# A change to a kernel

A Trainium2 kernel in Tile. Each change is traced through the code before it is run; then its result is given, and at the end why.

## The inputs

From the reference program:

~~~python
kernel_name = 'mk_gnn_resnorm_d1_gnn_r8_2b60a8'
~~~

The reference program's inputs, by name, type and shape:

~~~text
x: float32 [1250, 512]
src: int32 [40000]
dst: int32 [40000]
edge_attr_3: float32 [40000, 3]
edge_weight: float32 [40000]
L0_gnn_W1: float32 [128, 128]
L0_gnn_b1: float32 [128]
L0_gnn_W2: float32 [20, 384]
L0_gnn_b2: float32 [384]
L0_gnn_W3: float32 [128, 384]
L0_gnn_b3: float32 [384]
L0_gnn_U: float32 [128, 128]
L0_gnn_V: float32 [128, 128]
L0_gnn_Wu1: float32 [256, 128]
L0_gnn_bu1: float32 [128]
L0_gnn_Wu2: float32 [128, 384]
L0_gnn_bu2: float32 [384]
~~~

## The kernel

This version passes the check below. Parts that the changes do not touch are left out, as marked.

~~~python
import itertools
import math
from contextlib import ExitStack
import numpy as np
import concourse.bass as bass
import concourse.tile as tile
from concourse import mybir
from concourse._compat import with_exitstack
F32 = mybir.dt.float32
F16 = mybir.dt.float16
BF16 = mybir.dt.bfloat16
F32R = mybir.dt.float32r
# ... lines 13 to 16 left out
PSUM = bass.MemoryType.PSUM
P = 128
# ... lines 19 to 31 left out
CPG = 4
# ... lines 33 to 35 left out
GSPAN = CPG * SHARE
# ... lines 37 to 41 left out
REC = 8
GROUP = 4
# ... lines 44 to 71 left out
):
    nc = tc.nc
    n_nodes, width = x.shape
    n_edges = src.shape[0]
    NB = -(-n_nodes // P)
    tail = n_nodes - (NB - 1) * P
    NCH = -(-n_edges // CHUNK)
    NGR = -(-NCH // CPG)
    NCP = NGR * CPG
# ... lines 81 to 84 left out
    sh.n_nodes, sh.width, sh.n_edges, sh.NB, sh.tail = n_nodes, width, n_edges, NB, tail
# ... lines 86 to 94 left out
    front = front_scope.enter_context(tc.tile_pool(name="front", bufs=1))
# ... lines 96 to 108 left out
    def numbers(shape, pattern, base, step, name):
        t = const.tile(shape, F32, name=name)
        nc.gpsimd.iota(
            t, pattern=pattern, base=base, channel_multiplier=step,
# ... lines 113 to 123 left out
    sh.nodes = const.tile([P, NB * width], F32, name="nodes")
    sh.xt = sh.nodes.rearrange("p (b f) -> p b f", f=width)
# ... lines 126 to 129 left out
    assert all(0 <= inside - (SHARE * c - MARGIN) < WIN for c in range(full, NCP))
# ... lines 131 to 136 left out
    size = CPG * (V + 2 * C)
    sh.more = const.tile([P, 3 * size], F32, name="more")
    sh.rooms = [
        t[:, k * size : (k + 1) * size].rearrange("p (t f) -> p t f", t=CPG)
# ... lines 141 to 147 left out
    load_all_nodes(nc.scalar, slice(V, width))
# ... lines 149 to 192 left out
    sh.basis = const.tile([P, TPC * CPG, FEAT], F32, name="basis")
    nc.gpsimd.memset(sh.basis[:, :, N_RBF:], 0.0)
    nc.gpsimd.memset(sh.basis[:, :, N_RBF], 1.0)
    sh.node_x = const.tile([P, width], F32, name="node_x")
    nc.gpsimd.memset(sh.node_x, 0.0)
    sh.ones, sh.ident, sh.lane, sh.part, sh.half_n = ones, ident, lane, part, half_n
    sh.carried = fields.tile([P, NGR, TPC * CPG, CARRY], F32, name="carried")
    sh.attr, sh.local = sh.carried[:, :, :, :3], sh.carried[:, :, :, 3]
    sh.weight = fields.tile([P, NGR, TPC * CPG], F32, name="weight")
    sh.src_i = fields.tile([P, NGR, TPC * CPG], I32, name="src_i")
    sh.src_f = fields.tile([P, NGR, TPC * CPG], F32, name="src_f")
    sh.table1 = tc.dram_tile([NB * P, V + 2 * C], F32, name="table1")
    sh.table2 = tc.dram_tile([NB * P, width], F32, name="table2")
    def by_tile(ps, t, col, per, to, bufs=2):
# ... lines 207 to 210 left out
        nc.scalar.copy(
            to.rearrange("p g (i j) -> p i g j", i=TPC),
            tp[:, :, :NCP].rearrange("p i (g j) -> p i g j", j=CPG),
# ... lines 214 to 217 left out
    def turn_s(blocks):
# ... lines 219 to 223 left out
        nc.scalar.copy(s_t[:, :n], tp[:, :n])
        return s_t[:, :n]
    def inner_layer(s_t, blocks):
        step = blocks[1] - blocks[0]
        hp = ps_front.tile([C, 4 * P], F32, name="pp", bufs=4)[:, : len(blocks) * P]
        nc.tensor.matmul(hp, sh.w1_sb, s_t, start=True, stop=True)
        nc.scalar.activation(
            by_block[:, blocks[0] : blocks[-1] + 1 : step, :],
# ... lines 232 to 255 left out
    assert NB == 10
# ... lines 257 to 286 left out
    ends = front.tile([NCP, 2], F32)
    nc.vector.tensor_reduce(ends[:, 0:1], local_r, AX.X, ALU.min)
    make_rows((2,))
    inner_layer(next_s, (5, 6, 7, 8))
    nc.vector.tensor_reduce(ends[:, 1:2], local_r, AX.X, ALU.max)
    misses = front.tile([NCP, 1], F32)
    nc.vector.tensor_scalar(ends[:, 1:2], ends[:, 1:2], float(WIN - 1), None, op0=ALU.is_gt)
    nc.vector.scalar_tensor_tensor(
        misses, ends[:, 0:1], 0.0, ends[:, 1:2], op0=ALU.is_lt, op1=ALU.max
# ... lines 296 to 331 left out
def load_nodes(engine, sh, to, first, end, cols, at=0):
# ... lines 333 to 372 left out
def second_table(tc, sh):
    nc = tc.nc
    NB, width, x1, ident = sh.NB, sh.width, sh.x1, sh.ident
    with tc.tile_pool(name="upd1", bufs=1) as one, tc.tile_pool(
        name="upd2", bufs=1
    ) as two, tc.tile_pool(name="ps_upd", bufs=1, space=PSUM) as ps_upd:
        vu = one.tile([P, NB, V], F32)
        vv = one.tile([P, NB, V], F32)
        s_t, length = (
            sh.more[:, first : first + NB * P].rearrange("p (b n) -> p b n", b=NB)
            for first in (NB * width, NB * (width + P))
        )
        for b in range(NB):
# ... lines 386 to 390 left out
            nc.scalar.copy(s_t[:, b, :], tp[:, 3, :])
# ... lines 392 to 399 left out
            nc.scalar.copy(vu[:, b, :], vu_p.rearrange("p i c -> p (i c)"))
# ... lines 401 to 406 left out
            nc.scalar.copy(vv[:, b, :], vv_flat)
# ... lines 408 to 413 left out
        for b in range(NB):
# ... lines 415 to 430 left out
            row = two.tile([P, width], F32)
# ... lines 432 to 459 left out
def first_table(tc, sh):
    nc = tc.nc
    NB = sh.NB
    with tc.tile_pool(name="node1", bufs=1) as one, tc.tile_pool(
        name="node2", bufs=2
    ) as two, tc.tile_pool(name="ps_node", bufs=2, space=PSUM) as ps_node:
# ... lines 466 to 482 left out
def table_row(nc, sh, pp, b, row):
    nc.scalar.copy(row[:, V:], pp[:, C:])
# ... lines 485 to 490 left out
def windowed(tc, sh):
    nc = tc.nc
    NB, NGR, NCH, width = sh.NB, sh.NGR, sh.NCH, sh.width
# ... lines 494 to 496 left out
    BANK = 512
    EPG = TPC * CPG
    CASTS = 2
    FADES = 4
    assert NP == PARTS * LOW and P == 2 * GSPAN and WIN == 2 * SHARE and NGR == 2 * NB
    assert NB * width == 2 * CPG * (V + 2 * C)
    assert LOW == 2 * P and PARTS * REACH <= BANK and sh.n_nodes + MARGIN <= NP
    def lanes(g, i, j):
        c = g * CPG + j
# ... lines 506 to 510 left out
    NT = len(batches)
    def tiles(g, i):
        return [j for j in range(CPG) if lanes(g, i, j)]
# ... lines 514 to 521 left out
    def group_rows(g):
        return max(j + 1 for j in range(CPG) if lanes(g, 0, j)) * WIN
    def last_tile(g, j):
        return max(i for i in range(TPC) if lanes(g, i, j))
    resid = tc.dram_tile([NP, width], F32, name="resid")
    spilled = tc.dram_tile([(NB + 2) * P, width], F32, name="spilled")
    counts = sh.counts
    by_group = counts.rearrange("s (p h) n -> s h p n", h=2)
    with tc.tile_pool(name="msg", bufs=4) as pool, tc.tile_pool(
        name="rbf", bufs=1
    ) as rbf, tc.manual_schedule(), ExitStack() as banks:
        number = sh.number
        turn = pool.tile([P, 2, EPG, N_RBF], F32, name="turn", bufs=1)
        upper, lower = (
            pool.tile([P, NB, width], F32R, name=name, bufs=1) for name in ("upper", "lower")
# ... lines 537 to 569 left out
        def split_sources(step):
            if step == 0:
# ... lines 572 to 589 left out
        sums = {1: pool.tile([P, width], F32, name="sums_1", bufs=2)}
        def work():
            return ps_work.tile([P, BANK], F32, name="work")
# ... lines 593 to 596 left out
        def gather(t, behind=None):
            g, i = batches[t]
            rows_t = next(rooms)
            for j in tiles(g, i):
                n = lanes(g, i, j)
                got = nc.gpsimd.indirect_dma_start(
# ... lines 603 to 605 left out
                    in_offset=bass.IndirectOffsetOnAxis(
                        ap=sh.src_i[:n, g, i * CPG + j : i * CPG + j + 1], axis=0
# ... lines 608 to 637 left out
        def spare_columns(links):
            spare = links[:, PARTS * REACH :]
            assert N_RBF + FADES * EPG <= BANK - PARTS * REACH
            nc.scalar.copy(spare[:, :N_RBF], sh.half_n)
            halves.append(spare[:, :N_RBF])
            return spare[:, N_RBF : N_RBF + FADES * EPG]
        def bring_fades(g):
            n = min(FADES, NGR - g) * EPG
            nc.scalar.copy(fades_at[:, :n], fade[:, g * EPG : g * EPG + n])
# ... lines 647 to 654 left out
        def carry(g):
            nc.scalar.copy(basis[:, :, N_RBF + 1 : N_RBF + 1 + CARRY], sh.carried[:, g])
        def turn_basis(g):
            tp = work()
            for i in range(TPC):
                nc.tensor.transpose(
                    tp[:, i * P : (i + 1) * P],
                    basis[:, i * CPG : (i + 1) * CPG, :].rearrange("p t f -> p (t f)"), ident,
                )
            turned[g] = pool.tile([P, TPC, P], F32, name="basis_t", bufs=2)
            nc.scalar.copy(turned[g].rearrange("p i e -> p (i e)"), tp)
# ... lines 666 to 671 left out
        def make_hot(t):
            hots[t] = pool.tile([P, CPG, WIN], F32, name="hot", bufs=2)
            spread[t] = pool.tile([P, CPG, 3, WIN], F32, name="spread", bufs=2)
            clear_rest(t, hots[t])
            clear_rest(t, spread[t])
            for js, n, m in runs(*batches[t]):
                shape = [m, n, WIN]
                nc.vector.tensor_tensor(
                    hots[t][:m, js, :],
                    lane[:m, None, :WIN].to_broadcast(shape),
                    eb[:m, js, V + 3 : V + 4].to_broadcast(shape),
                    op=ALU.is_equal,
                )
        def make_spread(t):
            for js, n, m in runs(*batches[t]):
                shape = [m, n, 3, WIN]
                nc.vector.tensor_mul(
                    spread[t][:m, js],
                    hots[t][:m, js, None, :].to_broadcast(shape),
                    eb[:m, js, V : V + 3, None].to_broadcast(shape),
                )
        def distances(t):
            g, i = batches[t]
            onehots[t] = pool.tile([P, CPG, P], F16, name="one", bufs=3)
            for j in tiles(g, i):
                e = g * EPG + i * CPG + j
# ... lines 698 to 700 left out
        def mark_sources(t):
            g, i = batches[t]
            for j in tiles(g, i):
                e = g * EPG + i * CPG + j
# ... lines 705 to 708 left out
        def edge_factors(t):
            g, i = batches[t]
            for j in tiles(g, i):
                rows = slice(j * FEAT, j * FEAT + N_RBF + 1 + CARRY)
                made = nc.tensor.matmul(
                    eb[:, j, : V + CARRY], turned[g][rows, i, :], sh.w2_sb[rows, :],
# ... lines 715 to 717 left out
        def messages(t):
# ... lines 719 to 721 left out
            for js, n, m in runs(g, i):
                nc.vector.tensor_mul(msg[:m, js, V:], msg[:m, js, V:], eb[:m, js, C:V])
            make_spread(t)
            for js, n, m in runs(g, i):
                nc.vector.tensor_mul(
                    msg[:m, js, :V].rearrange("p t (k c) -> p t k c", k=3),
                    msg[:m, js, :V].rearrange("p t (k c) -> p t k c", k=3),
                    eb[:m, js, None, :C].to_broadcast([m, n, 3, C]),
# ... lines 730 to 732 left out
        def make_pair(t):
            g, i = batches[t]
            pair = pool.tile([P, CPG, PARTS * WIN], F16, name="pair", bufs=2)
            for js, n, m in runs(g, i):
                e = g * EPG + i * CPG + js.start
# ... lines 738 to 747 left out
        def add_messages(t):
            g, i = batches[t]
            if i == 0:
                aggs[g] = ps_sum.tile([P, width], F32, name="agg")
            agg, msg, js = aggs[g], msgs.pop(t), tiles(g, i)
            for j in js:
                nc.tensor.matmul(
                    agg[j * WIN : (j + 1) * WIN, :], hots[t][:, j, :],
                    msg[:, j, :width], start=(i == 0), stop=False, skip_group_check=True,
                )
            for c in range(3):
                for j in js:
                    nc.tensor.matmul(
                        agg[j * WIN : (j + 1) * WIN, c * C : (c + 1) * C],
                        spread[t][:, j, c, :], msg[:, j, width:],
# ... lines 763 to 765 left out
        def count_links(t):
# ... lines 767 to 769 left out
            adj, one, pair, js = adjs[g], onehots.pop(t), pairs.pop(t), tiles(g, i)
            to = adj[:, : PARTS * REACH].rearrange("s (p n) -> s p n", n=REACH)
# ... lines 772 to 785 left out
        def close_group(g):
            agg, rows = aggs.pop(g), group_rows(g)
            if g % 2 == 0:
                assert rows == P
                sums[g] = pool.tile([P, width], F32, name="sums_0", bufs=1)
                nc.scalar.copy(sums[g], agg)
            else:
                if rows < KEPT:
                    assert rows == P - WIN
                    nc.vector.memset(sums[g][rows:KEPT, :], 0.0)
                own = min(rows, KEPT)
                nc.scalar.copy(sums[g][:own, :], agg[:own, :])
            adj = links(g)
            if g + 1 < NGR:
                passed[g + 1] = pool.tile([P, PARTS, REACH - GSPAN], F32, name="passed", bufs=1)
                nc.scalar.copy(passed[g + 1], adj[:, :, GSPAN:])
            high = pool.tile([P, PARTS, GSPAN], F32, name="high", bufs=1)
            nc.scalar.activation(
                high, adj[:, :, :GSPAN], AF.Identity, scale=1.0 / PACK, bias=magic[:, 0:1]
            )
            nc.scalar.activation(kept(g, 1), high, AF.Identity, bias=magic[:, 1:2])
            if g % 2 and g + 2 < NGR:
                assert rows == P
                sums[g + 2] = pool.tile([P, width], F32, name="sums_1", bufs=2)
                nc.scalar.copy(sums[g + 2][P - WIN :, :], agg[P - WIN :, :])
# ... lines 811 to 824 left out
        def sum_block(b, k):
            if k == 0:
                blks[b] = (
                    work() if b < NB - 1 else ps_sum.tile([P, BANK], F32, name="begun")
# ... lines 829 to 833 left out
        def fetch_nodes(b):
            rows = sh.n_nodes + MARGIN - b * P
            nc.gpsimd.memset(node_x[rows // 32 * 32 :, :], 0.0)
            load_nodes(nc.sync, sh, node_x[:, None, :], b, b + 1, slice(0, width), b)
# ... lines 838 to 850 left out
        def keep_part(b, k):
            rows = slice(k * QUARTER, (k + 1) * QUARTER)
            after_factors(nc.sync.dma_start(
                resid[b * P + rows.start : b * P + rows.stop, :], sh.h_t[rows, :width]
            ))
        def take_block(b):
            blk, xb = blks.pop(b), node_x
            x1 = pool.tile([P, width], F32, name="x1", bufs=2)
# ... lines 859 to 865 left out
        def keep_rest(b):
            both = sh.h_t[:, :width]
# ... lines 868 to 874 left out
        def turn_nodes(b):
            tp = work() if b < NB - 1 else ps_sum.tile([P, width], F32, name="agg")
# ... lines 877 to 881 left out
            nc.scalar.copy(x_t.rearrange("p i n -> p (i n)"), tp)
            upd[b] = [x_t]
        def times_u(b):
            x_t = upd[b][0]
            vu_p = work() if b < NB - 1 else ps_sum.tile([P, BANK], F32, name="adj")
# ... lines 887 to 893 left out
        def keep_vu(b):
            vu = pool.tile([P, V], F32, name="vu", bufs=1)
            nc.scalar.copy(vu, upd[b][1])
            upd[b][1] = vu
        def times_uv(b):
            x_t = upd[b][0]
            vv_p = work() if b < NB - 1 else ps_sum.tile([P, BANK], F32, name="begun")
# ... lines 901 to 907 left out
            if b < NB - 1:
                vv = pool.tile([P, V], F32, name="vv", bufs=1)
                nc.scalar.copy(vv, vv_p[:, :V])
# ... lines 911 to 927 left out
                nc.tensor.transpose(tp[:, :P], square, ident)
            else:
                over_parts(tp[:, :P], square, True)
            upd[b].append(tp)
        def ready_root():
            nc.scalar.activation(rooted, quarter, AF.Sqrt)
        def root(b):
            tp = upd[b].pop()
            n_t = pool.tile([C, P], F32, name="n_t", bufs=1)
            nc.scalar.activation(n_t, tp[:, :P], AF.Sqrt)
            upd[b].append(n_t)
        def hidden(b):
            x_t, vu, vv, n_t = upd[b]
            hp = work()
            nc.tensor.matmul(hp[:, :P], sh.wu1_sb[:, 0, :], n_t, start=True, stop=False)
            nc.tensor.matmul(hp[:, :P], sh.wu1_sb[:, 1, :], x_t[:, 3, :], start=False, stop=True)
            upd[b] = [hp, vu, vv]
        def curve(b):
            hp = upd[b][0]
            h_t = pool.tile([C, P], F32, name="h_t", bufs=1)
            nc.scalar.activation(h_t, hp[:, :P], AF.Silu, bias=sh.bu1_sb)
            if b == NB - 1:
                keep_vu(b)
            upd[b] = upd[b][1:] + [h_t]
        def layer(out, h_t, h, stop):
            bias = sh.bias[:, V + h * C : V + (h + 1) * C]
            nc.tensor.matmul(out, sh.ones_r, bias, start=True, stop=False)
            nc.tensor.matmul(out, h_t, sh.wu2_sb[:, h, :], start=False, stop=stop)
        def factors(b):
            vu, vv, h_t = upd[b]
            sp = work()
            if b == NB - 1:
                nc.tensor.matmul(sp[:, : 2 * C], sh.ones_r, sh.bias[:, V:], start=True, stop=False)
                nc.tensor.matmul(
                    sp[:, : 2 * C], h_t, sh.wu2_sb.rearrange("p h c -> p (h c)"),
                    start=False, stop=True,
                )
                upd[b] = [vu, vv, sp[:, C : 2 * C], sp[:, :C]]
                return
            layer(sp[:, :C], h_t, 0, True)
            s1 = pool.tile([P, C], F32, name="s1", bufs=1)
            nc.scalar.copy(s1, sp[:, :C])
            upd[b].append(s1)
        def scale_row(b):
            vu, vv, h_t, s1 = upd[b]
            row = x1s[b][:, :V]
            nc.vector.tensor_mul(
                row.rearrange("p (c k) -> p c k", k=3),
                vu.rearrange("p (c k) -> p c k", k=3),
                s1[:, :, None].to_broadcast([P, C, 3]),
            )
        def dot_row(b):
            vu, vv, h_t, s1 = upd[b]
            prod = pool.tile([P, V], F32, name="square", bufs=1)
            nc.vector.tensor_mul(prod, x1s[b][:, :V], vv)
            upd[b] = [h_t, prod]
        def end_row(b):
            h_t, prod = upd.pop(b)
            s = x1s[b][:, V:]
            if b == NB - 1:
                for to in upper[:, b, V:], s:
                    nc.vector.tensor_add(to, prod, h_t)
                part_row(b, 1)
                ended.append(
                    nc.vector.tensor_sub(lower[:, b, V:], s, upper[:, b, V:].bitcast(F32))
                )
                return
            sp = work()
            if b in by_vector:
                layer(sp[:, :C], h_t, 1, True)
                nc.vector.tensor_add(s, prod, sp[:, :C])
                return
            layer(sp[:, :C], h_t, 1, False)
            over_parts(sp[:, :C], prod, False)
            nc.scalar.copy(x1s[b][:, V:], sp[:, :C])
        def part_row(b, k):
            cols = slice(0, width if b < NB - 1 else V)
            to = upper[:, b, cols]
            if k == 0:
                nc.scalar.copy(to, x1s[b][:, cols])
# ... lines 1008 to 1024 stand in the diff
        def rows_from(ap, first, n):
            return ap[first * P : (first + n) * P, :].rearrange("(n p) f -> p n f", p=P)
        def load_begun(first):
            n = min(5, len(chains) - first)
            to = five_rows()
            nc.sync.dma_start(to[:, :n, :], rows_from(spilled, first, n))
            for k in range(n):
                partial.setdefault(row_order[first + k][0], []).append(to[:, k, :])
        def load_rest(first):
            n = min(5, NB - 1 - first)
            to = five_rows()
            nc.sync.dma_start(to[:, :n, :], rows_from(resid, first, n))
            for k in range(n):
                b = first + k
                rest[b] = to[:, k, :]
        def add_begun(bs):
            for b in bs:
                for part in partial.pop(b):
                    behind_rows(nc.gpsimd.tensor_add(rest[b], rest[b], part))
        def behind_rows(made):
            if ended:
                tc.add_manual_dep(
                    made.ins, ended[0].ins.name, sync,
                    reason="so that DVE ends the last rows with no other engine at its ports",
                )
        casts = {}
        def cast_counts(copy, name, bufs, size, blocks):
            to = pool.tile([P, size, P], F32R, name=name, bufs=bufs)
            n = 0
            for begin, end, b, wide in blocks:
                m = (end - begin) * wide
                view = counts[:, begin:end, b * P : (b + wide) * P]
                if wide > 1:
                    assert end == begin + 1
                    view = view.rearrange("s a (b n) -> s (a b) n", n=P)
                cast = copy(to[:, n : n + m, :], view)
                behind_rows(cast)
                for k in range(m):
                    casts[(begin, b + k) if wide > 1 else (begin + k, b)] = to[:, n + k, :]
                n += m
        def products(acc, b, first, end, start, stop):
            for a in range(first, end):
                for k, rows in enumerate((upper, lower)):
                    nc.tensor.matmul(
                        acc, casts[a, b], rows[:, a, :],
                        start=(start and a == first and k == 0),
                        stop=(stop and a == end - 1 and k == 1),
                    )
        begun, partial = {}, {}
        def begin_out(chain, a):
            b, begin, end = chain
            if a == begin:
                accs[b] = ps_sum.tile([P, BANK], F32, name="begun")
            products(accs[b], b, a, a + 1, a == begin, a == end - 1)
            if a == end - 1:
                to = pool.tile([P, width], F32, name="begun", bufs=1)
                nc.scalar.copy(to, accs.pop(b))
                n = row_order.index(chain)
                nc.sync.dma_start(spilled[n * P : (n + 1) * P, :], to)
        def add_out(b, first, end):
            new = b not in accs
            if new:
                accs[b] = accumulator(b)
            products(accs[b], b, first, end, new, end == NB)
        ending = {}
        def end_out(b):
            row = rest.pop(b)
            nc.vector.tensor_add(row, row, accs.pop(b))
            stats = pool.tile([P, 6], F32, name="stats")
            nc.vector.bn_stats(stats, row)
            moments = pool.tile([P, 2], F32, name="moments")
            nc.vector.bn_aggr(moments, stats)
            scale = pool.tile([P, 2], F32, name="scale")
            nc.scalar.activation(scale[:, 0:1], moments[:, 1:2], AF.Sqrt, bias=eps)
            nc.scalar.activation(scale[:, 1:2], moments[:, 0:1], AF.Identity, scale=-1.0)
            ending[b] = row, scale, moments[:, 0:1]
        def norm_out(b, engine=None):
            row, scale, mean = ending.pop(b)
            nc.vector.reciprocal(scale[:, 0:1], scale[:, 0:1])
            if engine is None:
# ... lines 1105 to 1118 left out
        last_step = {}
        for t, (g, _) in enumerate(batches):
            last_step[g] = t
        first, early, late, dve, mid = {}, {}, {}, {}, {}
        def at(when, step, rank, fn, *args):
            when.setdefault(step, []).append((rank, fn, args))
        for g in range(NGR):
            end = last_step[g] + 1
            at(early, end, 0, close_group, g)
            at(dve, end, 5, low_counts, g)
        for t in range(NT):
            if t + 1 < NT:
                at(first, t, 9, distances, t + 1)
                at(early, t, 5, mark_sources, t + 1)
        for g in range(1, NGR, 2):
            base, n = 4 * g - 4, min(2, NGR - g)
            at(dve, max(0, base - 3), 4, make_turns, g, n, 0)
            at(dve, max(0, base - 2), 5, make_turns, g, n, 1)
            at(dve, base - 1 if base else 1, 6, make_turns, g, n, 2)
            at(dve, base + 1, 7, make_turns, g, n, 3)
            at(dve, base + 2, 5, make_basis, g)
            at(early, base + 2, 7, carry, g)
            at(first, base + 3, 1, turn_basis, g)
            if n > 1:
                at(dve, base + 3, 4, make_basis, g + 1)
                at(early, base + 3, 7, carry, g + 1)
                at(early, base + 5, 1, turn_basis, g + 1)
        begins, ends = [], {}
        for b in range(NB):
            begin = last_step[2 * b + 1] + 1
            begins.append(begin)
            if b < NB - 1:
                assert begin == 8 * b + 8
                at(late, begin, 1, sum_block, b, 0)
                at(first, begin + 1, 1, sum_block, b, 1)
                links_at = (
                    (dve, 1, 1, take_block), (dve, 2, 6, keep_rest), (early, 3, 6, turn_nodes),
                    (early, 4, 1, times_u), (late, 4, 1, times_uv), (late, 5, 1, lengths),
                    (first, 6, 3, root), (late, 6, 1, hidden), (first, 7, 1, curve),
                    (late, 7, 1, factors), (dve, 8, 1, scale_row),
                    (dve, 9 if begin + 10 < NT else 8, 3, dot_row),
                )
                last = (early, 10, 6)
            else:
                at(late, begin - 2, 9, sum_block, b, 0)
                at(late, begin, 1, sum_block, b, 1)
                links_at = (
                    (dve, 0, 3, take_block), (dve, 1, 2, keep_rest), (early, 1, 6, turn_nodes),
                    (early, 2, 1, times_uv), (late, 2, 1, times_u), (late, 3, 1, lengths),
                    (first, 4, 3, root), (early, 4, 1, hidden), (first, 5, 1, curve),
                    (early, 5, 1, factors), (dve, 6, 1, scale_row),
                    (dve, 6, 1, dot_row),
                )
                last = (first, 7, 1)
            if b in by_vector:
                for step in (4, 8) if b < NB - 1 else (2, 6):
                    if b < NB - 1 and step == 4:
                        at(first, begin + step + 1, 0, add_parts, b)
                    else:
                        at(dve, begin + step, 4, add_parts, b)
            if b < NB - 1:
                for k in range(4):
                    at(mid, begin - 5 + k, 1, fetch_part, b, k)
            else:
                at(dve, begin - 3, 9, fetch_nodes, b)
            if b < NB - 2:
                for k in range(4):
                    at(mid, begin + 7 + k // 2, 2, keep_part, b, k)
            for when, step, rank, fn in links_at:
                at(when, begin + step, rank, fn, b)
            when, step, rank = last
            if begin + step < NT:
                ends[b] = end = begin + step
                at(when, end, rank, end_row, b)
                parts = (first, end + 1, 2), (dve, end + 1, 6)
            else:
                ends[b] = end = begin + min(step, 9)
                at(first, end, 1, end_row, b)
                parts = ((dve, end, 9),) * 2 if b < NB - 1 else ((dve, end - 1, 2),)
            if b == NB - 3:
                parts = parts[0], (dve, NT - 1, 9)
            if b == NB - 2:
                parts = parts[0], (dve, begins[b] + 10, 5)
# ... lines 1202 to 1222 stand in the diff
            if a == chain[1]:
                block = (a, chain[2], chain[0], 1)
                at(dve, step - 1, 9, cast_counts, nc.scalar.copy, "cast", CASTS, NB - 1, [block])
            at(when, step, 8, begin_out, chain, a)
            after = step + 1 if a == chain[2] - 1 else step
        at(early, NT, 1, ready_root)
        at(dve, NT - 4, 2, load_rest, 0)
# ... lines 1230 to 1241 stand in the diff
            (early, 0, 1), (late, 0, 2), (early, 1, 1), (late, 2, 1), (late, 3, 1),
            (late, 4, 2), (early, 5, 3), (late, 5, 7),
        )
        left = iter(units)
        for when, step, n in spare:
            for b, a in itertools.islice(left, n):
                at(when, NT + step, 7, add_out, b, a, a + 1)
# ... lines 1249 to 1263 stand in the diff
                fn(*args)
        att_r, wgt_r = sh.att_r, sh.wgt_r
        def turn_u():
            tp = work()
            nc.tensor.transpose(tp[:, :C], sh.u_sb, ident)
            ut = pool.tile([C, P], F32, name="n_t", bufs=1)
            nc.scalar.copy(ut, tp[:, :C])
            upd["ut"] = ut
        def make_uv():
            tp = work()
            nc.tensor.matmul(tp[:, :C], upd.pop("ut"), sh.v_sb, start=True, stop=True)
            nc.scalar.copy(uv_sb, tp[:, :C])
        at(late, 1, 1, turn_u)
        at(late, 2, 1, make_uv)
        def turn_weights():
            sh.by_tile(ps_rows, wgt_r, 0, 1, sh.weight)
        def turn_attr(k):
            sh.by_tile(ps_rows, att_r, k, 3, sh.attr[:, :, :, k])
        uv_sb = pool.tile([C, C], F32, name="uv", bufs=1)
        with tc.tile_pool(name="ps_rows", bufs=1, space=PSUM) as ps_rows:
            turn_weights()
            ratios()
            cosines()
            for k in range(4):
                make_turns(0, 1, k)
            for k in range(3):
                turn_attr(k)
            fades(0)
            fades(1)
            make_basis(0)
            carry(0)
            split_sources(0)
            split_sources(1)
            nc.vector.memset(sums[1][P - WIN :, :], 0.0)
        ps_work = banks.enter_context(tc.tile_pool(name="ps_work", bufs=1, space=PSUM))
        ps_sum = banks.enter_context(tc.tile_pool(name="ps_sum", bufs=1, space=PSUM))
        eb = ps_work.tile([P, CPG, BANK], F32, name="eb")
        all_links = ps_sum.tile([P, BANK], F32, name="adj")
        fades_at = spare_columns(all_links)
        turn_basis(0)
        bring_fades(1)
        for g in range(1 + FADES, NGR, FADES):
            at(early, 4 * g - 3, 6, bring_fades, g)
        distances(0)
        mark_sources(0)
        ahead = 4
        for t in range(min(ahead, NT)):
            gather(t)
        edge_factors(0)
        for t in range(max(*first, *early, *late, *dve, *mid) + 1):
            if t < NT:
                messages(t)
            run(first, t)
            if 1 <= t <= NT:
                add_messages(t - 1)
                count_links(t - 1)
            run(early, t)
            if t + 1 < NT:
                made = edge_factors(t + 1)
            if t + ahead < NT:
                gather(t + ahead, made if t + ahead < NT - 2 else None)
# ... lines 1325 to 1340 stand in the diff
                store_out(order[k - 2], nc.sync)
            if k == NB - 1:
                norm_out(order[k - 1])
            end_out(order[k])
            for b in out_behind.get(order[k], ()):
                add_out(b, first_out.get(b, 0), NB)
        store_out(order[-2], nc.scalar)
        norm_out(order[-1], nc.vector)
        store_out(order[-1], nc.scalar)
def general(tc, sh):
    with ExitStack() as ctx:
        _general(ctx, tc, sh)
def _general(ctx, tc, sh):
    nc = tc.nc
    n_edges, width, NB = sh.n_edges, sh.width, sh.NB
    lane, ident = sh.lane, sh.ident
    nc.vector.memset(sh.xt[:, NB - 1, :], 0.0)
    nc.scalar.dma_start(
        sh.xt[:, : NB - 1, :], sh.x[: (NB - 1) * P, :].rearrange("(b p) f -> p b f", p=P)
    )
    nc.scalar.dma_start(sh.xt[: sh.tail, NB - 1, :], sh.x[(NB - 1) * P :, :])
    first_table(tc, sh)
    EP = max(p for p in range(1, P + 1) if n_edges % p == 0)
    EJ = n_edges // EP
    NG = n_edges // (GROUP * P) + NB
    NT = NG * GROUP
    edges = ctx.enter_context(tc.tile_pool(name="edges", bufs=1))
    sh.bu2_sb = edges.tile([P, 2, C], F32, name="bu2_sb")
    for h, first in ((0, 0), (1, 2 * C)):
        part_of = bass.AP(tensor=sh.bu2.tensor, offset=sh.bu2.offset + first, ap=[[0, P], [1, C]])
        nc.sync.dma_start(sh.bu2_sb[:, h, :], part_of)
    x1 = sh.x1 = sh.xt
    xt = sh.more[:, : NB * width].rearrange("p (b f) -> p b f", f=width)
    nc.vector.memset(xt[:, NB - 1, :], 0.0)
    nc.scalar.dma_start(
        xt[:, : NB - 1, :], sh.x[: (NB - 1) * P, :].rearrange("(b p) f -> p b f", p=P)
    )
    nc.scalar.dma_start(xt[: sh.tail, NB - 1, :], sh.x[(NB - 1) * P :, :])
    sort_scope = ctx.enter_context(ExitStack())
    sort_pool = sort_scope.enter_context(tc.tile_pool(name="sort", bufs=1))
    dst_i = sort_pool.tile([EP, EJ], I32)
    nc.sync.dma_start(dst_i, sh.dst.rearrange("(p j) -> p j", p=EP))
    src_e = sort_pool.tile([EP, EJ], I32)
    nc.sync.dma_start(src_e, sh.src.rearrange("(p j) -> p j", p=EP))
    attr_e = sort_pool.tile([EP, EJ, 3], F32)
    nc.sync.dma_start(attr_e, sh.edge_attr.rearrange("(p j) k -> p j k", p=EP))
    assert EJ <= sh.NGR * TPC * CPG
    weight_e = sh.weight.rearrange("p g t -> p (g t)")[:EP, :EJ]
    nc.sync.dma_start(weight_e, sh.edge_weight.rearrange("(p j) -> p j", p=EP))
    before = edges.tile([P, P], F32)
    diff = sort_pool.tile([P, P], I32)
    nc.gpsimd.iota(diff, pattern=[[1, P]], base=0, channel_multiplier=-1)
    nc.vector.tensor_scalar(before, diff, 0.0, None, op0=ALU.is_gt)
    ones = sort_pool.tile([P, EJ], F32)
    nc.vector.memset(ones, 1.0)
    group_no = edges.tile([P, NG], F32)
    nc.gpsimd.iota(
        group_no, pattern=[[1, NG]], base=0, channel_multiplier=0,
        allow_small_or_imprecise_dtypes=True,
    )
    zeros = sh.node_x
    records = tc.dram_tile([P * NT, REC], F32, name="records")
    sums1 = tc.dram_tile([NG * P, width], F32, name="sums1")
    sums2 = tc.dram_tile([NG * P, width], F32, name="sums2")
    slots = edges.tile([P, NT, REC], F32)
    nc.gpsimd.memset(slots, 0.0)
    nc.gpsimd.memset(slots[:, :, 3], 1.0)
    nc.gpsimd.memset(slots[:, :, 4], -1.0)
    nc.sync.dma_start(records.rearrange("(p t) f -> p t f", t=NT), slots)
    blk_i = sort_pool.tile([EP, EJ], I32)
    nc.vector.tensor_scalar(blk_i, dst_i, 7, None, op0=ALU.logical_shift_right)
    low_i = sort_pool.tile([EP, EJ], I32)
    nc.vector.tensor_scalar(low_i, dst_i, P - 1, None, op0=ALU.bitwise_and)
    rec_e = sort_pool.tile([EP, EJ, REC], F32)
    nc.gpsimd.memset(rec_e[:, :, 6:8], 0.0)
    nc.gpsimd.tensor_copy(rec_e[:, :, 0:3], attr_e)
    nc.gpsimd.tensor_copy(rec_e[:, :, 3], weight_e)
    nc.gpsimd.tensor_copy(rec_e[:, :, 4], low_i)
    nc.gpsimd.tensor_copy(rec_e[:, :, 5], src_e)
    assert EJ <= width
# ... lines 1421 to 1431 left out
    first = sort_pool.tile([EP, NB], F32)
    with tc.tile_pool(name="ps_sort", bufs=1, space=PSUM) as ps_sort:
# ... lines 1434 to 1455 left out
    slot = sort_pool.tile([EP, EJ], F32)
# ... lines 1457 to 1464 left out
    nc.vector.scalar_tensor_tensor(row_i, lane_i, float(NT), tile_i, op0=ALU.mult, op1=ALU.add)
# ... lines 1466 to 1487 left out
    got = nc.sync.dma_start(slots, records.rearrange("(p t) f -> p t f", t=NT))
# ... lines 1489 to 1491 left out
    src_i = edges.tile([P, NT], I32)
    nc.vector.tensor_copy(src_i, slots[:, :, 5])
    basis = edges.tile([P, NT, FEAT], F32)
# ... lines 1495 to 1497 left out
    TQ = NT // NQ
    with tc.tile_pool(name="rbf", bufs=2) as rbf:
        for q in range(NQ):
            ts = slice(q * TQ, (q + 1) * TQ)
            wave = waves(nc, rbf, turns(nc, rbf, slots[:, ts, 3], sh.half_n, TQ), TQ)
            damp(nc, rbf, slots[:, ts, 3], wave, basis[:, ts, :], TQ)
    def edge_sums(table, sums, begin, finish, add, pool, ps_agg):
# ... lines 1505 to 1507 left out
        def close_group(g):
            total_g = pool.tile([P, width], F32, name="total_g", bufs=4)
# ... lines 1510 to 1514 left out
        for step in range(NT + LAG):
            t = step
            if t < NT:
# ... lines 1518 to 1526 left out
                nc.vector.tensor_scalar(hots[t], lane, slots[:, t, 4:5], None, op0=ALU.is_equal)
            t = step - LAG
            if t >= 0:
                g, i = divmod(t, GROUP)
                if i == 0:
                    aggs[g] = ps_agg.tile([P, width], F32, name="agg")
# ... lines 1533 to 1538 left out
        for b in range(NB):
            block = pool.tile([P, width], F32, name="block", bufs=4)
# ... lines 1541 to 1547 left out
    with tc.tile_pool(name="msg", bufs=4) as pool, tc.tile_pool(
        name="ps_agg", bufs=2, space=PSUM
    ) as ps_agg, tc.tile_pool(name="ps_eb", bufs=4, space=PSUM) as ps_eb, tc.tile_pool(
        name="ps_bt", bufs=2, space=PSUM
    ) as ps_bt, tc.manual_schedule():
        basis_t, ebs, msgs = {}, {}, {}
        def turn_basis(g):
# ... lines 1555 to 1559 left out
            nc.scalar.copy(basis_t[g], tp)
        def edge_factors(t):
# ... lines 1562 to 1564 left out
            ebs[t] = ps_eb.tile([P, V], F32, name="eb")
# ... lines 1566 to 1569 left out
        def begin1(t, rows_t):
            if t + LEAD < NT:
                edge_factors(t + LEAD)
            eb = ebs.pop(t)
            msg = pool.tile([P, V + 2 * C], F32, name="msg")
            nc.vector.tensor_mul(msg[:, V:], rows_t[:, V:], eb[:, C:])
            along = pool.tile([P, V], F32, name="along")
            for k in range(3):
                nc.scalar.activation(
                    along[:, k * C : (k + 1) * C], msg[:, V + C :], AF.Copy,
                    scale=slots[:, t, k : k + 1],
                )
            nc.vector.tensor_mul(
                by_component(msg[:, :V]),
                by_component(rows_t[:, :V]),
                eb[:, None, :C].to_broadcast([P, 3, C]),
# ... lines 1586 to 1603 left out
    with tc.tile_pool(name="fin", bufs=3) as pool, tc.tile_pool(
        name="ps_fin", bufs=2, space=PSUM
    ) as ps_agg:
        nc.vector.tensor_add(xt, xt, x1)
        def add2(b, block):
            nc.vector.tensor_add(x1[:, b, :], xt[:, b, :], block)
            n = P if b < NB - 1 else sh.tail
            y = pool.tile([P, width], F32, name="y")
# ... lines 1612 to 1644 left out
~~~

## The check

Each version is built for the chip and then run in the instruction-level simulator with its race detector on. The run must end, and the outputs must be finite and agree with the reference within bounds. A version can fail by a data race, a semaphore race, a deadlock, NaN or inf, wrong values, a read of memory that it has not written, or a refusal by the build. The simulator fills memory that was never written with NaN and refuses most reads of bytes that still belong to an earlier tile. Tile gives a tile its slot at its first write; tiles of one tag take their slots in the order in which the code first writes them, while other ready work may be reordered; a deadlock over slots is found when the kernel is built.

## Change 1, to the kernel above

~~~diff
--- before.py
+++ after.py
@@ -1008,17 +1008,14 @@
             else:
                 nc.vector.tensor_sub(lower[:, b, cols], x1s[b][:, cols], to.bitcast(F32))
         accs, rest, ended = {}, {}, []
-        ACCS = 1 + 2 + CPG
+        in_factors = (1, 3, 5, 2)
         def accumulator(b):
-            if b == ACCS + 1:
+            if b in in_factors:
+                return eb[:, (in_factors.index(b) + 2) % CPG, :]
+            if b == NB - 1:
                 return work()
-            if b in (0, ACCS):
-                return ps_sum.tile([P, width], F32, name="agg")
-            if b in (1, ACCS + 2):
-                return ps_sum.tile([P, BANK], F32, name="adj")
-            if b == 2:
-                return ps_sum.tile([P, BANK], F32, name="begun")
-            return eb[:, b - 3, :]
+            name = {0: "agg", 7: "agg", 6: "adj", 8: "adj", 4: "begun"}[b]
+            return ps_sum.tile([P, width], F32, name=name)
         def five_rows():
             to = next(rooms)
             return to.rearrange("p h f -> p (h f)").rearrange("p (n f) -> p n f", f=width)
@@ -1202,21 +1199,21 @@
             for k, (when, step, rank) in enumerate(parts):
                 at(when, step, rank, part_row, b, k)
         chains = (
-            (0, 0, 3), (1, 0, 3), (2, 0, 3), (3, 0, 4), (4, 0, 4), (5, 0, 5),
-            (0, 3, 5), (1, 3, 5), (6, 0, 6), (2, 3, 6), (7, 0, 7), (3, 4, 7),
+            (0, 0, 2), (2, 0, 2), (0, 2, 3), (3, 0, 4), (4, 0, 4), (1, 0, 5),
+            (5, 0, 5), (6, 0, 6), (0, 3, 6), (7, 0, 7), (2, 2, 7), (8, 0, 7),
         )
         row_order = sorted(chains)
         for b, _, end in row_order:
             begun[b] = end
         units = [(chain, a) for chain in chains for a in range(*chain[1:])]
         slots = (
-            (0, early), (1, late), (2, late), (3, late), (4, early),
+            (0, early), (0, late), (1, late), (2, late), (3, early), (3, late), (4, early),
             (4, late), (5, late), (6, late), (7, early), (7, late),
         )
         after = 0
-        free_slots = [(8 * c + step, when) for c in range(4, NB) for step, when in slots]
+        free_slots = [(8 * c + step, when) for c in range(3, NB) for step, when in slots]
         for chain, a in units:
-            ready = max(ends[a] + 2, last_step[2 * chain[0] + 1] + 4, after)
+            ready = max(ends[a] + 2, last_step[2 * chain[0] + 1] + 3, after)
             while free_slots[0][0] < ready:
                 free_slots.pop(0)
             step, when = free_slots.pop(0)
@@ -1230,12 +1227,12 @@
         for step, first_row in zip((NT - 2, NT - 1, NT + 1), range(0, len(chains), 5), strict=True):
             at(dve, step, 8, load_begun, first_row)
         at(dve, NT, 8, load_rest, 5)
-        for step, bs in ((NT, (0, 1)), (NT + 1, (3, 2))):
+        for step, bs in ((NT, (0, 1)), (NT + 1, (2, 3))):
             at(dve, step, 10, add_begun, bs)
-        at(first, ends[NB - 1], 8, add_begun, (4, 5, 6))
-        at(first, ends[NB - 1], 10, add_begun, (7,))
+        at(first, ends[NB - 1], 8, add_begun, (5, 6, 7, 4))
+        at(first, ends[NB - 1], 12, add_begun, (8,))
         old = NB - 1
-        soonest = (4, 5, 6, 3, 0)
+        soonest = in_factors + (0,)
         units = [(b, a) for b in soonest for a in range(begun[b], old - 1)]
         units += [(b, old - 1) for b in soonest]
         spare = (
@@ -1249,15 +1246,15 @@
         assert next(left, None) is None
         copy = nc.gpsimd.tensor_copy
         at(
-            dve, NT + 2, 8, cast_counts, copy, "cast_last", 1, NB + 2,
-            [(old, NB, 0, NB), (begun[ACCS], old, ACCS, 1)],
+            dve, NT + 1, 9, cast_counts, copy, "cast_last", 1, NB + 2,
+            [(old, NB, 0, NB), (begun[7], old, 7, 1)],
         )
         for when, step, rank, bs in (
-            (dve, NT - 2, 9, (4, 5)), (dve, NT - 2, 9, (6, 3, 0)), (first, ends[NB - 1], 0, (1, 2)),
-            (first, ends[NB - 1], 9, (old,)), (first, ends[NB - 1], 11, (ACCS + 1,)),
+            (dve, NT - 2, 9, (1, 2, 0)), (dve, NT - 2, 9, (3, 5)), (first, ends[NB - 1], 0, (6, 4)),
+            (first, ends[NB - 1], 9, (old,)), (first, ends[NB - 1], 11, (old - 1,)),
         ):
             blocks = [(begun.get(b, 0), old, b, 1) for b in bs]
-            by = nc.scalar.copy if bs == (1, 2) else copy
+            by = nc.scalar.copy if bs == (6, 4) else copy
             at(when, step, rank, cast_counts, by, "cast", CASTS, NB - 1, blocks)
         def run(when, step):
             for _, fn, args in sorted(when.get(step, []), key=lambda task: task[0]):
@@ -1325,16 +1322,15 @@
             run(mid, t)
             run(late, t)
             run(dve, t)
-        assert NB == ACCS + 3
-        soon_out = 0, 3, 4
+        soon_out = 0, 1, 2
         for k, rows in enumerate((upper, lower)):
             for b in soon_out:
                 nc.tensor.matmul(
                     accs[b], casts[old, b], rows[:, old, :], start=False, stop=(k == 1)
                 )
-        order = (0, 3, 4, 1, 2, 5, 6, ACCS, old, ACCS + 1)
-        first_out = {1: begun[1], 2: begun[2], 5: old, 6: old, ACCS: begun[ACCS]}
-        out_behind = {0: (1, 2), 4: (5, 6, ACCS), 1: (old, ACCS + 1)}
+        order = (0, 1, 2, 3, 5, 6, 7, 4, old, old - 1)
+        first_out = {b: begun[b] for b in (4, 6, 7, 8)} | {3: old, 5: old}
+        out_behind = {0: (3, 5, 6), 1: (7, 4, old), 6: (old - 1,)}
         for k in range(NB):
             if k > 1:
                 norm_out(order[k - 2])
~~~

### Trace

1. The diff, hunk by hunk.
 - `accumulator`: blocks 1, 3, 5, 2 go to `eb` banks 2, 3, 0, 1. Block 9 goes to `work`, 0 and 7 to `agg`, 6 and 8 to `adj`, 4 to `begun`.
 - Chains: a new list of 12 chains, and block 8 now has one. The slot list has 12 entries per 8 steps, from step 24. The counts margin drops from +4 to +3.
 - `add_begun`: new orders, and block 8 is added at rank 12. `soonest` becomes (1,3,5,2,0).
 - Casts: `cast_last` moves to step NT+1, rank 9. The `cast` groups are redrawn.
 - Tail: `soon_out`, `order`, `first_out` and `out_behind` are redrawn, and an assert goes.

2. Sizes. `V + 2*C` is 640 and `NB * width == 2 * CPG * 640` gives width 512 = BANK. So `[P, width]` under `adj` and `begun` has the same shape as before. PSUM: `eb` 4 banks, `work` 1, and `agg`, `adj`, `begun` 3, which makes 8.

3. NT. `assert rows == P - WIN` and `NGR == 2 * NB` point to a last group with at least its first chunks full. Then all four tiles of group 19 exist and NT = 80. With `begin == 8 * b + 8`, `last_step[2b+1]` is 8b+7. `ends[b]` is 8b+18 up to b=7, `ends[8]` = 81 and `ends[9]` = 87. The lines defining `batches` are left out.

4. Chain schedule by hand, with `ready = max(8a+20, 8b+10, after)`.
 - (0,0,2): 24 early, 28 early. (2,0,2): 29, 30. (0,2,3): 36. (3,0,4): 37, 38, 39, 44. (4,0,4): 45 to 47.
 - (1,0,5): 48 to 50, 52. (5,0,5): 53 to 56. (6,0,6): 58 to 61. (0,3,6): 62, 63.
 - (7,0,7): 66 to 70. (2,2,7): 71 early to 73. (8,0,7): 74 late, 75 early and late, 76 early and late, 77 late, 78 late.
 - The free list reaches 79, so it does not run out.

5. Is +3 too early for the counts? Chain 8 starts at 74 and its cast is in dve 73. `at(dve, end, 5, low_counts, g)` for group 17 is dve 72, and `close_group` is early 72. The counts are written first. Rows: a=6 ends at 66, and its parts are at first 67 and dve 67. Its earliest read is 70. For a=0 the parts are at 19 and the read is at 24.

6. Does chain 8 collide with the other user of PSUM `begun`? `at(late, begin - 2, 9, sum_block, b, 0)` for b=9 is late 78, rank 9. The last `begin_out` is late 78, rank 8, and its `nc.scalar.copy(to, accs.pop(b))` is issued there. The block sum follows by one rank, so TensorE never waits for its own later work. This is tight, and it rests on NT = 80. A smaller NT would make it a slot deadlock, but groups 0 to 18 end on the asserted grid, and with chunks 76 and 77 full the last group has four tiles.

7. Spill and load. Sorted rows 0 to 4 are (0,0,2), (0,2,3), (0,3,6), (1,0,5), (2,0,2), all done by 63 and loaded at 78. Rows 5 to 9 are (2,2,7), 3, 4, 5, 6, done by 73 and loaded at 79. Rows 10 and 11 are 7 and 8, done by 78 and loaded at 81. `range(0, 12, 5)` has three entries, as strict zip asks. `spilled` has 12 blocks. `next(rooms)` is taken as often and at the same steps as before.

8. `add_begun`. At 80: 0 and 1. At 81, rank 10: 2 (both parts) and 3. At 87: 5, 6, 7, 4, then 8. `load_rest(5)` at dve 80 gives n = min(5,4) = 4, so `rest[8]` exists. Every key is popped once.

9. Units. `begun` is 0:6, 1:5, 2:7, 3:4, 4:4, 5:5, 6:6, 7:7, 8:7. The first list has 3+4+3+1+2 = 13 and five more make 18. The spare counts 1+2+1+1+1+2+3+7 make 18, so the assert holds. (1,5) is early 80, and (1,7) is late 80 after `lower[7]` at dve 79. The five a=8 units are in late 85, after the parts of 8 at dve 81 and 82. `agg` is first taken by block 0 in late 85, after the tile of `turn_nodes(9)` from step 81.

10. `eb`: could block 1 in bank 2 overwrite factors still needed? `messages(79)` is traced at t=79 and no `edge_factors` follows. The read precedes the write in the trace, so Tile orders them by tile history. The first product has `start`, which clears that whole bank (the Trainium skill, PSUM page). Each of the four banks holds one group only.

11. Cast sizes. (1,2,0): 4+2+3 = 9 of 9. (3,5): 5+4 = 9. (6,4): 3+5 = 8. (9): 9. (8): 2. `cast_last`: 10+2 = 12 = NB+2. `cast_last` at dve 81 reads counts of group 19 written in early 80. Keys (9,b) come from it for every b, as do (7,7) and (8,7).

12. Cast slots, bufs 2. At 78, (1,2,0) takes the slot of chain (2,2,7), finished at 73. (3,5) takes chain 8's slot, finished in late 78 before dve. (6,4) at 87 rank 0 reuses the second slot; its readers ended in late 85. (9) reuses the first, likewise. (8) waits for the products of 6 and 4, which stand in the tail.

13. Can that last wait close a cycle? Behind GpSimd's cast of 8 stands `add_begun((8,))`. TensorE then runs the soon products, 3, 5, 6 at k=0, and 7, 4, 9 at k=1. Block 7 needs `agg`, freed by `end_out(0)`. Block 4 needs `begun`, freed by `dot_row(9)` at 86. Block 6 needs `adj`, freed by `keep_vu` at 85. None needs GpSimd work behind the cast. The wait resolves.

14. The tail. Block 9 takes `work` after `factors(9)`, whose readers end with `end_row(9)` at 87. Block 8 takes `adj` in k=5, right after `end_out(6)`. `first_out` gives 3 and 5 the value 9, 4, 6, 7 and 8 their begun ends, and 9 gets 0. So every block sums a=0..9 exactly once: block 0 is 0-2, 2-3, 3-6, 6-8, 8, 9. Every entry of `order` is accumulated before its `end_out`. `order` holds all ten, ending 9, 8 as before.

15. Names. Every printed use of `ACCS` is replaced. The bodies of `norm_out` and `store_out` are partly left out, so a leftover use there cannot be excluded.

16. Weighing. No fault was found. The riskiest new access is chain 8's hold on PSUM `begun` until late 78. It is closed by `at(when, step, 8, begin_out, chain, a)` ranking before the block sum's 9. The GpSimd cast of block 8 waiting for the tail comes next and also resolves. The forecast is a pass.

Verdict before the run: it passes the check (chance of passing: 84 in 100).

### Result

The version passed the check. It also gave the right result on a Trainium2 chip.

## Why change 1 passed

A near version deadlocked:

~~~text
DeadlockException: Deadlock detected!
Tile cast_5760 (needed by I-5761, InstTensorCopy from kernel.py::1060) is waiting for a slot of tag 'cast' (without tag= or offset=, a tile's tag is its name) of pool 'msg' (bufs=2); all of that tag's slots are held by cast_5719, cast_5757.
Tile begun_5754 (needed by I-5755, InstMatmult from kernel.py::830) is waiting for a slot of tag 'begun' (without tag= or offset=, a tile's tag is its name) of pool 'ps_sum' (bufs=1); all of that tag's slots are held by begun_5751.
If the tiles on a line above must be live at the same time, raise bufs= for their tag or give some of them another tag.
  line 1641, in kernel: with tile.TileContext(nc) as tc:
~~~

From that version to this one (the hunks that bear on the fault; 4 others are left out):

~~~diff
--- before.py
+++ after.py
@@ -1203,6 +1200,6 @@
                 at(when, step, rank, part_row, b, k)
         chains = (
-            (0, 0, 2), (0, 2, 3), (3, 0, 4), (1, 0, 4), (5, 0, 5), (2, 0, 5),
-            (4, 0, 6), (6, 0, 6), (0, 3, 7), (7, 0, 7), (8, 0, 6), (1, 4, 7),
+            (0, 0, 2), (2, 0, 2), (0, 2, 3), (3, 0, 4), (4, 0, 4), (1, 0, 5),
+            (5, 0, 5), (6, 0, 6), (0, 3, 6), (7, 0, 7), (2, 2, 7), (8, 0, 7),
         )
         row_order = sorted(chains)
@@ -1250,13 +1247,13 @@
         copy = nc.gpsimd.tensor_copy
         at(
-            dve, NT + 2, 8, cast_counts, copy, "cast_last", 1, NB + 2,
-            [(old, NB, 0, NB), (begun[ACCS], old, ACCS, 1)],
+            dve, NT + 1, 9, cast_counts, copy, "cast_last", 1, NB + 2,
+            [(old, NB, 0, NB), (begun[7], old, 7, 1)],
         )
         for when, step, rank, bs in (
-            (dve, NT - 2, 9, (2, 3)), (dve, NT - 2, 9, (4, 5, 0)), (first, ends[NB - 1], 0, (1, 6)),
-            (first, ends[NB - 1], 9, (old,)), (first, ends[NB - 1], 11, (ACCS + 1,)),
+            (dve, NT - 2, 9, (1, 2, 0)), (dve, NT - 2, 9, (3, 5)), (first, ends[NB - 1], 0, (6, 4)),
+            (first, ends[NB - 1], 9, (old,)), (first, ends[NB - 1], 11, (old - 1,)),
         ):
             blocks = [(begun.get(b, 0), old, b, 1) for b in bs]
-            by = nc.scalar.copy if bs == (1, 6) else copy
+            by = nc.scalar.copy if bs == (6, 4) else copy
             at(when, step, rank, cast_counts, by, "cast", CASTS, NB - 1, blocks)
         def run(when, step):
~~~

The tightest place is the one PSUM slot of tag `begun` around step 78. `at(late, begin - 2, 9, sum_block, b, 0)` takes it for the last block. A chain holds it from its first product until `nc.scalar.copy(to, accs.pop(b))`, issued when `a == end - 1`.

Running the slot loop with NT = 80, the last chain `(8, 0, 7)` gets 74 late, 75 early and late, 76 early and late, 77 late, 78 late. Its last unit has rank 8, so the chain is closed and copied before the block sum, rank 9, asks for the slot. By dve 78 the last readers of both `cast` slots stand earlier in the code.

In the near version the same loop places `(8, 0, 6)` at 74 to 77 and `(1, 4, 7)` at 78 late, 79 early and 79 late. The chain opens at rank 8, and the block sum behind it asks for `begun` while two of the chain's products come later in the code. `begun_5754` waiting on `begun_5751` fits this. The chain's cast, likely `cast_5719`, is also still needed. `cast_5757`, likely the first cast of NT - 2, takes the other slot, so `cast_5760` has none.

The deciding rule comes from the code and the stated slot rule: tiles of one tag get slots in the order of their first writes, with `bufs=1` for `begun`, and under `tc.manual_schedule()` TensorE issues its instructions in the order written.

The trace in hindsight. The forecast was right. 

Step 6 decided it: the last `begin_out` is at late 78, rank 8, one rank before the block sum. Step 4's slots recount the same. The near run confirms that a chain still open there deadlocks over `begun`. Step 12 covers the `cast` half, since the last chain's cast is finished with before dve 78.

Step 3 and the end of step 6 rested on left-out lines for NT = 80; the result and the near message fit that value. Step 13 argued that the tail's wait for a `cast` slot resolves; the pass settles this. It also settles step 15's doubt over a leftover `ACCS` on the path taken. A smaller NT is not run.

To carry over. When accumulation chains are reordered over a PSUM tag with one slot, run the slot allocator to the last unit and check that the last chain is copied out before the next user's first write, ranks within a step included. Check the chain's cast slots at the same point.
